# A change to a kernel

A Trainium2 kernel in Tile for eight cores. Each change is traced through the code before it is run; then its result is given, and at the end why.

## The inputs

From the reference program:

~~~python
kernel_name = 'mk_perceiver_d1_seqx_r4_56fbec'
~~~

The reference program's inputs, by name, type and shape, before any split over the cores:

~~~text
x: bfloat16 [128, 32, 256]
ctx_1024: bfloat16 [128, 257, 256]
L0_xattn_Wq: bfloat16 [256, 256]
L0_xattn_bq: bfloat16 [256]
L0_xattn_Wk: bfloat16 [256, 256]
L0_xattn_bk: bfloat16 [256]
L0_xattn_Wv: bfloat16 [256, 256]
L0_xattn_bv: bfloat16 [256]
L0_xattn_Wo: bfloat16 [256, 256]
L0_xattn_bo: bfloat16 [256]
L0_attn_in_w: bfloat16 [512, 256]
L0_attn_in_b: bfloat16 [512]
L0_attn_conv_w: bfloat16 [512, 1, 3]
L0_attn_conv_b: bfloat16 [512]
L0_attn_x_proj_w: bfloat16 [80, 512]
L0_attn_x_proj_b: bfloat16 [80]
L0_attn_dt_w: bfloat16 [512, 64]
L0_attn_dt_b: bfloat16 [512]
L0_attn_A_log: bfloat16 [512, 16]
L0_attn_D_param: bfloat16 [512]
L0_attn_out_w: bfloat16 [256, 512]
L0_attn_out_b: bfloat16 [256]
L0_ffn_w_gate: bfloat16 [1024, 256]
L0_ffn_w_up: bfloat16 [1024, 256]
L0_ffn_w_down: bfloat16 [256, 1024]
~~~

## The kernel

This version passes the check below.

~~~python
import concourse.bass as bass
from concourse import mybir
_BF = mybir.dt.bfloat16
_F16 = mybir.dt.float16
_F32 = mybir.dt.float32
_A = mybir.AluOpType
_F = mybir.ActivationFunctionType
_X = mybir.AxisListType.X
def input_shard_spec():
    ax = ("core_a", "core_b", "hbm")
    return {"x": (ax, None, None), "ctx_1024": (ax, None, None)}
def kernel(tc, ins, outs):
    nc = tc.nc
    x, ctx, out = ins["x"], ins["ctx_1024"], outs[0]
    V, S, G, T, D = nc.vector, nc.scalar, nc.gpsimd, nc.tensor, nc.sync
    NB, L, C = 16, 32, 256
    NT = 4
    with (
        tc.sbuf_pool(name="cst", bufs=1) as cp,
        tc.sbuf_pool(name="wk", bufs=2) as wp,
        tc.psum_pool(name="ps", bufs=2) as pp,
        tc.tile_pool(name="dr", bufs=1, space=bass.MemoryType.DRAM) as dp,
    ):
        pA_cm = tc.sbuf_pool(name="pA", bufs=1)
        pA = pA_cm.__enter__()
        def sa(shape, dt, name):
            return pA.tile(shape, dt, name=name)
        def sb(shape, dt, name):
            return cp.tile(shape, dt, name=name)
        def pbank(name="mm", bufs=5):
            return pp.tile([128, 512], _F32, name=name, tag=name, bufs=bufs)
        def ptr(name="tp", dt=_BF, bufs=3):
            return pp.tile([128, 1024], dt, name=name, tag="tp", bufs=bufs)
        def ldw(eng, name, key, pat, shape, mk=sa, **kw):
            t = mk(shape, _BF, name)
            eng.dma_start(out=t[:], in_=ins[key].rearrange(pat, **kw))
            return t
        ms = tc.manual_schedule()
        ms.__enter__()
        x_sb = sa([128, NT, C], _BF, "x_sb")
        xna = sa([128, NT, C], _BF, "xna")
        xnv = x.rearrange("(g b) l c -> (b l) g c", b=4)
        for k in range(2):
            (S, D)[k].dma_start(out=xna[:, k * 2:k * 2 + 2, :], in_=xnv[:, k * 2:k * 2 + 2, :])
        ident = sb([128, 128], _BF, "ident")
        G.memset(ident[:], 1.0)
        G.affine_select(out=ident[:], in_=ident[:], pattern=[[-1, 128]], compare_op=_A.is_equal,
                        fill=0.0, base=0, channel_multiplier=1)
        half = sb([128, 4], _F32, "half")
        G.memset(half[:], -0.5)
        wq = ldw(S, "wq", "L0_xattn_Wq", "(k p) c -> p k c", [128, 2, C], p=128)
        wk = ldw(S, "wkk", "L0_xattn_Wk", "(k p) c -> p k c", [128, 2, C], p=128)
        ctx_sb = sa([128, NB, 2, C], _BF, "ctx_sb")
        for g in range(4):
            D.dma_start(out=ctx_sb[:, g * 4:(g + 1) * 4],
                        in_=ctx[g * 4:(g + 1) * 4, 0:256, :].rearrange("b (p j) c -> p b j c", j=2))
        ctl = sa([16, C], _BF, "ctl")
        sm = sb([128, 104], _BF, "sm")
        with nc.allow_non_contiguous_dma(reason="small bias columns"):
            G.dma_start(out=sm[:, 92:94], in_=ins["L0_xattn_bq"].rearrange("(k p) -> p k", p=128))
        G.dma_start(out=ctl[:], in_=ctx[:, 256, :])
        G.dma_start(out=sm[:, 0:64], in_=ins["L0_attn_A_log"].rearrange("(p k) n -> p (k n)", k=4))
        G.dma_start(out=sm[:, 64:76], in_=ins["L0_attn_conv_w"].rearrange("(p k) o w -> p (k o w)", k=4))
        xv = x.rearrange("b (t l) c -> l b t c", t=NT)
        for l in range(8):
            (S if l < 2 else D).dma_start(out=x_sb[l * 16:(l + 1) * 16, :, :], in_=xv[l])
        wo = ldw(D, "wo", "L0_xattn_Wo", "(k p) c -> p k c", [128, 2, C], p=128)
        wv = ldw(D, "wv", "L0_xattn_Wv", "(k p) c -> p k c", [128, 2, C], p=128)
        inw = ldw(D, "inw", "L0_attn_in_w", "(p k) c -> p k c", [128, 4, C], k=4)
        xpw = ldw(D, "xpw", "L0_attn_x_proj_w", "a b -> a b", [80, 512])
        dtw = ldw(D, "dtw", "L0_attn_dt_w", "(p k) c -> p k c", [128, 4, 64], k=4)
        outw = ldw(D, "outw", "L0_attn_out_w", "(k p) d -> p k d", [128, 2, 512], mk=sb, p=128)
        wg = ldw(D, "wg", "L0_ffn_w_gate", "(p k) c -> p k c", [128, 8, C], mk=sb, k=8)
        wu = ldw(D, "wu", "L0_ffn_w_up", "(p k) c -> p k c", [128, 8, C], mk=sb, k=8)
        wd = ldw(D, "wd", "L0_ffn_w_down", "(k p) i -> p k i", [128, 2, 1024], mk=sb, p=128)
        def ln_bn(src):
            st = wp.tile([128, 6], _F32, name="st", tag="st", bufs=4)
            V.bn_stats(st[:], src)
            return st
        def ln_stats(src, k, mvt):
            V.bn_aggr(mvt[:, k, :], ln_bn(src)[:])
        def ln_rstd(mvt, rs, a, b):
            V.tensor_scalar(rs[:, a:b], mvt[:, a:b, 1], 1e-5, None, _A.add)
            G.tensor_tensor(rs[:, a:b], rs[:, a:b], half[:, a:b], _A.pow)
        xnT = sa([128, 2, 512], _BF, "xnT")
        mva = sa([128, NT, 2], _F32, "mva")
        rsa = sa([128, NT], _F32, "rsa")
        ctl128 = sa([128, C], _BF, "ctl128")
        V.memset(ctl128[:], 0.0)
        sts = [ln_bn(xna[:, t, :]) for t in range(NT)]
        for t in range(NT):
            V.bn_aggr(mva[:, t, :], sts[t][:])
        ln_rstd(mva, rsa, 0, NT)
        q = G
        q.dma_start(out=sm[:, 76:80], in_=ins["L0_attn_in_b"].rearrange("(p k) -> p k", k=4))
        q.dma_start(out=sm[:, 80:84], in_=ins["L0_attn_conv_b"].rearrange("(p k) -> p k", k=4))
        q.dma_start(out=sm[:, 84:88], in_=ins["L0_attn_dt_b"].rearrange("(p k) -> p k", k=4))
        q.dma_start(out=sm[:, 88:92], in_=ins["L0_attn_D_param"].rearrange("(p k) -> p k", k=4))
        with nc.allow_non_contiguous_dma(reason="small bias columns"):
            q.dma_start(out=sm[:, 94:96], in_=ins["L0_xattn_bv"].rearrange("(k p) -> p k", p=128))
            q.dma_start(out=sm[0:80, 96:97], in_=ins["L0_attn_x_proj_b"].rearrange("(p o) -> p o", o=1))
        ctlb = sa([128, 4, C], _BF, "ctlb")
        for b in range(4):
            G.dma_start(out=ctlb[b * 32:(b + 1) * 32, :, :],
                        in_=ctx.rearrange("(g b) s c -> b s g c", b=4)[b, 256:257].broadcast_to([32, 4, C]))
        bob = sa([128, C], _BF, "bob")
        q.dma_start(out=bob[:], in_=ins["L0_xattn_bo"].rearrange("(o c) -> o c", o=1).broadcast_to([128, C]))
        oub = sb([128, C], _BF, "oub")
        q.dma_start(out=oub[:], in_=ins["L0_attn_out_b"].rearrange("(o c) -> o c", o=1).broadcast_to([128, C]))
        identh = sb([128, 128], _F16, "identh")
        G.tensor_copy(identh[:], ident[:])
        onesf = sb([128, 128], _F32, "onesf")
        G.memset(onesf[:], 1.0)
        hp = sa([128, 4, 34 * 16], _BF, "hp")
        for h in range(4):
            G.memset(hp[:, h, 0:16], 0.0)
            G.memset(hp[:, h, 33 * 16:34 * 16], 0.0)
        dtT = sb([80, 4, 128], _BF, "dtT")
        G.memset(dtT[:], 0.0)
        neg192 = sb([128, 1], _F32, "neg192")
        G.memset(neg192[:], -192.0)
        neg1536 = sb([128, 1], _F32, "neg1536")
        G.memset(neg1536[:], -1536.0)
        def w4(dst, pt):
            return dst
        m1 = sa([128, 2, C], _BF, "m1")
        ps = pbank()
        for k in range(2):
            for o in range(2):
                T.matmul(ps[:, k * 256:(k + 1) * 256], wq[:, o, k * 128:(k + 1) * 128], wk[:, o, :],
                         start=(o == 0), stop=(o == 1))
        S.activation(m1[:].rearrange("p k c -> p (k c)"), ps[:], _F.Copy, scale=1.0 / 16.0)
        ctT = sa([128, 2, NB, 258], _BF, "ctT")
        def ctx_tr(b2, eng):
            pt = ptr()
            ptv = pt[:].rearrange("p (k b j t) -> p k b j t", k=2, b=2, j=2)
            for k in range(2):
                for b in range(2):
                    for j in range(2):
                        T.transpose(ptv[:, k, b, j, :], ctx_sb[:, b2 * 2 + b, j, k * 128:(k + 1) * 128], ident[:])
            pt4 = pt[:].rearrange("p (k b s) -> p k b s", k=2, b=2)
            if eng is V:
                V.tensor_copy(ctT[:, :, b2 * 2:b2 * 2 + 2, 0:256], pt4)
            else:
                S.activation(ctT[:, :, b2 * 2:b2 * 2 + 2, 0:256], pt4, _F.Copy)
        ctx_tr(0, S)
        ctx_tr(1, S)
        pt = ptr()
        ptv = pt[:].rearrange("p (k t) -> p k t", k=2)
        for t in range(NT):
            xn = pA.tile([128, C], _BF, name="xn", tag="xn", bufs=4)
            V.tensor_scalar(xn[:], xna[:, t, :], mva[:, t, 0:1], rsa[:, t:t + 1], _A.subtract, _A.mult)
            for k in range(2):
                T.transpose(ptv[:, k, t * 128:(t + 1) * 128], xn[:, k * 128:(k + 1) * 128], ident[:])
        V.tensor_copy(xnT[:, 0, :], pt[:, 0:512])
        S.activation(xnT[:, 1, :], pt[:, 512:1024], _F.Copy)
        xnTl = sa([128, 2, 512], _BF, "xnTl")
        qb = sb([128, 2], _F32, "qb")
        ps = pbank()
        for k in range(2):
            for o in range(2):
                T.matmul(ps[:, k:k + 1], wk[:, o, k * 128:(k + 1) * 128], sm[:, 92 + o:93 + o],
                         start=(o == 0), stop=(o == 1))
        V.tensor_scalar(qb[:], ps[:, 0:2], 1.0 / 16.0, None, _A.mult)
        ctx_tr(2, V)
        qT = sa([128, 2, 512], _BF, "qT")
        for k in range(2):
            ps = pbank()
            for c in range(2):
                T.matmul(ps[:], m1[:, c, k * 128:(k + 1) * 128], xnT[:, c, :], start=(c == 0), stop=(c == 1))
            if k == 0:
                S.activation(qT[:, k, :], ps[:], _F.Identity, bias=qb[:, k:k + 1])
            else:
                V.tensor_scalar(qT[:, k, :], ps[:], qb[:, k:k + 1], None, _A.add)
        ctx_tr(3, S)
        V.tensor_copy(ctl128[0:16, :], ctl[:])
        pt = ptr()
        for k in range(2):
            T.transpose(pt[:, k * 128:(k + 1) * 128], ctl128[:, k * 128:(k + 1) * 128], ident[:])
        for k in range(2):
            V.tensor_copy(ctT[:, k, :, 256], pt[:, k * 128:k * 128 + 16])
        sf = sb([128, 104], _F32, "sf")
        V.tensor_copy(sf[:, 0:96], sm[:, 0:96])
        V.tensor_copy(sf[0:80, 96:97], sm[0:80, 96:97])
        negA = sb([128, 64], _F32, "negA")
        S.activation(negA[:], sf[:, 0:64], _F.Exp)
        G.tensor_scalar(negA[:], negA[:], -1.0, 0.0, _A.mult, _A.add)
        xb = sa([128, NT, C], _F32, "xb")
        for t in range(NT):
            G.tensor_tensor(xb[:, t, :], x_sb[:, t, :], bob[:], _A.add)
        diag = sb([128, 12, 128], _BF, "diag")
        diagA = sb([128, 64, 128], _BF, "diagA")
        attT = sa([128, 2, 512], _BF, "attT")
        P, sr, PT, at, lt = [], [], [], [], []
        for g in range(4):
            ps = pbank()
            for b in range(4):
                for k in range(2):
                    T.matmul(ps[b * 32:(b + 1) * 32, 0:257],
                             qT[:, k, (g * 4 + b) * 32:(g * 4 + b + 1) * 32],
                             ctT[:, k, g * 4 + b, 0:257], start=(k == 0), stop=(k == 1),
                             tile_position=(0, b * 32))
            if g < 2:
                ctx_tr(g * 2 + 4, V)
                ctx_tr(g * 2 + 5, S)
            nm = sa([128, 1], _F32, "nm%d" % g)
            V.tensor_reduce(nm[:], ps[:, 0:257], _X, _A.max, negate=True)
            P.append(sa([128, 258], _BF, "P%d" % g))
            sr.append(sa([128, 2], _F32, "sr%d" % g))
            S.activation(P[g][:, 0:257], ps[:, 0:257], _F.Exp, bias=nm[:], accum_out=sr[g][:, 0:1])
        woT = sa([128, 2, C], _BF, "woT")
        wovT = sa([128, 2, C], _BF, "wovT")
        bvb = sa([128, 2, 128], _BF, "bvb")
        def base(t):
            ps = pbank()
            tl = slice(t * 128, (t + 1) * 128)
            for k in range(2):
                T.matmul(ps[:, 0:256], bvb[:, k, :], woT[:, k, :], start=(k == 0), stop=False)
            for k in range(2):
                T.matmul(ps[:, 0:256], xnTl[:, k, tl], woT[:, k, :], start=False, stop=(k == 1))
            V.tensor_tensor(xb[:, t, :], ps[:, 0:256], xb[:, t, :], _A.add)
        def pt_stage(g):
            pt = ptr()
            for j in range(2):
                T.transpose(pt[:, j * 128:(j + 1) * 128], P[g][:, j * 128:(j + 1) * 128], ident[:])
            PT.append(pA.tile([128, 2, 128], _BF, name="PT", tag="PT", bufs=4))
            V.tensor_copy(PT[g][:].rearrange("p j t -> p (j t)"), pt[:, 0:256])
            V.tensor_copy(sr[g][:, 1:2], P[g][:, 256:257])
            V.reciprocal(sr[g][:, 0:1], sr[g][:, 0:1])
            V.tensor_tensor(sr[g][:, 1:2], sr[g][:, 1:2], sr[g][:, 0:1], _A.mult)
            lt.append(pA.tile([128, C], _BF, name="lt", tag="lt", bufs=4))
            G.tensor_scalar(lt[g][:], ctlb[:, g, :], sr[g][:, 1:2], 1.0, _A.mult, _A.mult)
        def av_stage(g):
            ps2 = pbank()
            for b in range(4):
                for j in range(2):
                    T.matmul(ps2[b * 32:(b + 1) * 32, 0:256], PT[g][:, j, b * 32:(b + 1) * 32],
                             ctx_sb[:, g * 4 + b, j, :], start=(j == 0), stop=(j == 1),
                             tile_position=(0, b * 32))
            at.append(pA.tile([128, C], _BF, name="at", tag="at", bufs=4))
            V.scalar_tensor_tensor(at[g][:], ps2[:, 0:256], sr[g][:, 0:1], lt[g][:], _A.mult, _A.add)
        def at_stage(g):
            pt = ptr()
            for k in range(2):
                T.transpose(pt[:, k * 128:(k + 1) * 128], at[g][:, k * 128:(k + 1) * 128], ident[:])
            S.activation(attT[:].rearrange("p k (l b) -> p k b l", b=16)[:, :, g * 4:(g + 1) * 4, :],
                         pt[:, 0:256].rearrange("p (k b l) -> p k b l", k=2, b=4), _F.Copy)
        asum = sb([128, 8], _F32, "asum")
        ws = sb([128, 8], _F32, "ws")
        wgT = sb([128, 2, 1024], _BF, "wgT")
        wuT = sb([128, 2, 1024], _BF, "wuT")
        wdT = sb([128, 8, C], _BF, "wdT")
        owT = sb([128, 4, C], _BF, "owT")
        def q_abs(i):
            jnk = wp.tile([128, 1024], _BF, name="jnk", tag="gs")
            wf = (wg, wu, wd)[i][:].rearrange("p k c -> p (k c)")
            for k in range(2):
                S.activation(jnk[:], wf[:, k * 1024:(k + 1) * 1024], _F.Abs, accum_out=asum[:, k * 3 + i:k * 3 + i + 1])
        def q_scale():
            ps = pbank()
            for k in range(2):
                T.matmul(ps[:, 0:3], onesf[:], asum[:, k * 3:k * 3 + 3], start=(k == 0), stop=(k == 1))
            V.tensor_scalar(ws[:, 0:3], ps[:, 0:3], 1.0 / 262144.0, 1e-5, _A.mult, _A.max)
            V.reciprocal(ws[:, 3:6], ws[:, 0:3])
            V.tensor_scalar(ws[:, 0:3], ws[:, 0:3], 1.0 / 127.0, None, _A.mult)
        def q_round(i, eng):
            tb = (wg, wu, wd)[i][:].rearrange("p k c -> p (k c)")
            eng.tensor_scalar(tb, tb, ws[:, 3 + i:4 + i], 192.0, _A.mult, _A.add)
            V.tensor_scalar(tb, tb, 193.0, 191.0, _A.min, _A.max)
        def q_tr(i, c, eng):
            tb = (wg, wu, wd)[i][:].rearrange("p k c -> p (k c)")
            pt = ptr()
            if i < 2:
                dst = (wgT, wuT)[i][:, c, :]
                for k in range(8):
                    T.transpose(pt[:, k * 128:(k + 1) * 128], tb[:, k * 256 + c * 128:k * 256 + (c + 1) * 128], ident[:])
            else:
                tbv = tb.rearrange("p (o i k) -> p o k i", o=2, k=8)
                dst = wdT[:, c * 4:(c + 1) * 4, :].rearrange("p k c -> p (k c)")
                for k in range(4):
                    for o in range(2):
                        T.transpose(pt[:, k * 256 + o * 128:k * 256 + (o + 1) * 128], tbv[:, o, c * 4 + k, :], ident[:])
            if eng is V:
                V.tensor_scalar(dst, pt[:], -192.0, None, _A.add)
            else:
                S.activation(dst, pt[:], _F.Identity, bias=neg192[:])
        def mkdiagA(a, b, eng):
            for k in range(a, b):
                if eng is S:
                    S.activation(diagA[:, k, :], ident[:], _F.Copy, scale=negA[:, k:k + 1])
                else:
                    eng.tensor_scalar(diagA[:, k, :], ident[:], negA[:, k:k + 1], 1.0, _A.mult, _A.mult)
        pt = ptr()
        for m in range(2):
            for o in range(2):
                T.transpose(pt[:, m * 256 + o * 128:m * 256 + (o + 1) * 128], wo[:, o, m * 128:(m + 1) * 128], ident[:])
        S.activation(woT[:].rearrange("p k c -> p (k c)"), pt[:, 0:512], _F.Copy)
        for m in range(2):
            V.tensor_copy(bvb[:, m, :], sm[:, 94 + m:95 + m].broadcast_to([128, 128]))
        ps = pbank()
        for c in range(2):
            for m in range(2):
                T.matmul(ps[:, c * 256:(c + 1) * 256], wv[:, m, c * 128:(c + 1) * 128], woT[:, m, :],
                         start=(m == 0), stop=(m == 1))
        S.activation(wovT[:].rearrange("p k c -> p (k c)"), ps[:], _F.Copy)
        G.tensor_copy(xnTl[:, 0, :].rearrange("p (l b) -> p b l", b=16), xnT[:, 0, :].rearrange("p (b l) -> p b l", b=16))
        G.tensor_copy(xnTl[:, 1, :].rearrange("p (l b) -> p b l", b=16), xnT[:, 1, :].rearrange("p (b l) -> p b l", b=16))
        q_abs(0)
        pt_stage(0)
        pt_stage(1)
        pt_stage(2)
        av_stage(0)
        pt_stage(3)
        av_stage(1)
        at_stage(0)
        av_stage(2)
        at_stage(1)
        av_stage(3)
        base(0)
        base(1)
        at_stage(2)
        base(2)
        base(3)
        at_stage(3)
        for k in range(4):
            for w in range(3):
                G.tensor_scalar(diag[:, k * 3 + w, :], ident[:], sf[:, 64 + k * 3 + w:65 + k * 3 + w], 1.0, _A.mult, _A.mult)
        q_abs(1)
        q_abs(2)
        mkdiagA(0, 6, G)
        x1 = sb([128, NT, C], _F32, "x1")
        xn1T = sa([128, 2, 512], _BF, "xn1T")
        def spin(n):
            ps = pbank()
            for _ in range(n):
                T.matmul(ps[:], ident[:], xnT[:, 0, :], start=True, stop=True)
        mvb = sa([128, NT, 2], _F32, "mvb")
        rsb = sa([128, NT], _F32, "rsb")
        for t in range(NT):
            ps = pbank()
            tl = slice(t * 128, (t + 1) * 128)
            for k in range(2):
                T.matmul(ps[:, 0:256], attT[:, k, tl], wovT[:, k, :], start=(k == 0), stop=(k == 1))
            V.tensor_tensor(x1[:, t, :], ps[:, 0:256], xb[:, t, :], _A.add)
            if t:
                sts[t - 1] = ln_bn(x1[:, t - 1, :])
            if t > 1:
                V.bn_aggr(mvb[:, t - 2, :], sts[t - 2][:])
            if t == 3:
                ln_rstd(mvb, rsb, 0, 2)
        sts[3] = ln_bn(x1[:, 3, :])
        V.bn_aggr(mvb[:, 2, :], sts[2][:])
        V.bn_aggr(mvb[:, 3, :], sts[3][:])
        ln_rstd(mvb, rsb, 2, 4)
        spin(4)
        inwT = sa([128, 2, 4, 128], _BF, "inwT")
        pt = ptr()
        ptv = pt[:].rearrange("p (k h d) -> p k h d", k=2, h=4)
        for k in range(2):
            for h in range(4):
                T.transpose(ptv[:, k, h, :], inw[:, h, k * 128:(k + 1) * 128], ident[:])
        S.activation(inwT[:].rearrange("p k h d -> p (k h d)"), pt[:], _F.Copy)
        q_scale()
        mkdiagA(6, 64, G)
        xpT = sb([128, 4, 80], _BF, "xpT")
        pt = ptr()
        for h in range(4):
            T.transpose(pt[:, h * 128:h * 128 + 80],
                        xpw[:].rearrange("a (p k) -> a k p", k=4)[:, h, :], ident[0:80, 0:80])
        V.tensor_copy(xpT[:], pt[:, 0:512].rearrange("p (h a) -> p h a", h=4)[:, :, 0:80])
        pt = ptr()
        for h in range(4):
            T.transpose(pt[0:64, h * 128:(h + 1) * 128], dtw[:, h, :], ident[:])
        V.tensor_copy(dtT[0:64].rearrange("p h d -> p (h d)"), pt[0:64, 0:512])
        pt1 = ptr()
        ptv = pt1[:].rearrange("p (k t) -> p k t", k=2)
        for t in range(NT):
            xn = pA.tile([128, C], _BF, name="xn1", tag="xn", bufs=4)
            V.tensor_scalar(xn[:], x1[:, t, :], mvb[:, t, 0:1], rsb[:, t:t + 1], _A.subtract, _A.mult)
            for k in range(2):
                T.transpose(ptv[:, k, t * 128:(t + 1) * 128], xn[:, k * 128:(k + 1) * 128], ident[:])
        V.tensor_copy(xn1T[:, 0, :], pt1[:, 0:512])
        S.activation(xn1T[:, 1, :], pt1[:, 512:1024], _F.Copy)
        uT = sb([128, 4, 512], _BF, "uT")
        def inproj(h):
            ps = pbank()
            for k in range(2):
                T.matmul(ps[:], inwT[:, k, h, :], xn1T[:, k, :], start=(k == 0), stop=(k == 1))
            if h % 2:
                V.tensor_scalar(hp[:, h, 16:16 + 512], ps[:], sf[:, 76 + h:77 + h], None, _A.add)
            else:
                S.activation(hp[:, h, 16:16 + 512], ps[:], _F.Identity, bias=sf[:, 76 + h:77 + h])
        def conv(h):
            ps = pbank()
            for w in range(3):
                T.matmul(ps[:], diag[:, h * 3 + w, :], hp[:, h, w * 16:w * 16 + 512], start=(w == 0), stop=(w == 2))
            S.activation(uT[:, h, :], ps[:], _F.Silu, bias=sf[:, 80 + h:81 + h])
        inproj(0)
        inproj(1)
        q_round(0, V)
        inproj(2)
        conv(0)
        inproj(3)
        q_round(1, V)
        conv(1)
        conv(2)
        conv(3)
        xd = sb([80, 512], _BF, "xd")
        ps = pbank()
        for h in range(4):
            T.matmul(ps[0:80, :], xpT[:, h, :], uT[:, h, :], start=(h == 0), stop=(h == 3))
        V.tensor_scalar(xd[:], ps[0:80, :], sf[0:80, 96:97], None, _A.add)
        Bd = dp.tile([512, 16], _BF, name="Bd")
        Bdv = Bd[:].rearrange("(l n) b -> n l b", n=16)
        D.dma_start(out=Bdv, in_=xd[64:80, :].rearrange("n (l b) -> n l b", b=16))
        Bbc = sb([128, L * 256], _BF, "Bbc")
        for i in range(4):
            D.dma_start(out=Bbc[:, i * 2048:(i + 1) * 2048],
                        in_=Bd[i * 128:(i + 1) * 128, :].rearrange("(o a) b -> o (a b)", o=1).broadcast_to([128, 2048]))
        de = sb([128, 4, 512], _BF, "de")
        du = sb([128, 4, 512], _BF, "du")
        uD = sb([128, 4, 512], _BF, "uD")
        for h in range(4):
            ps = pbank()
            T.matmul(ps[:], dtT[:, h, :], xd[:], start=True, stop=True)
            S.activation(de[:, h, :], ps[:], _F.Softplus, bias=sf[:, 84 + h:85 + h])
            V.tensor_tensor(du[:, h, :], de[:, h, :], uT[:, h, :], _A.mult)
        for h in range(4):
            G.tensor_scalar(uD[:, h, :], uT[:, h, :], sf[:, 88 + h:89 + h], 1.0, _A.mult, _A.mult)
        for t in range(NT):
            G.tensor_tensor(x1[:, t, :], x1[:, t, :], oub[:], _A.add)
        pA_cm.__exit__(None, None, None)
        pB_cm = tc.sbuf_pool(name="pB", bufs=1, reuse_waits="tile")
        pB = pB_cm.__enter__()
        dq = [pB.tile([128, 8, 4, 16, 16], _F16, name="dA%d" % t, tag="dA", bufs=2) for t in range(NT)]
        cq = [pB.tile([128, 8, 4, 16, 16], _BF, name="cc%d" % t, tag="cc", bufs=3) for t in range(NT)]
        mine = [sb([128, C], _BF, "mine%d" % t) for t in range(NT)]
        mvc = sb([128, NT, 2], _F32, "mvc")
        rsc = sb([128, NT], _F32, "rsc")
        def exps(t):
            for h in range(4):
                for ng in range(4):
                    ps = pbank()
                    for n in range(4):
                        T.matmul(ps[:, n * 128:(n + 1) * 128], diagA[:, h * 16 + ng * 4 + n, :],
                                 de[:, h, t * 128:(t + 1) * 128], start=True, stop=True)
                    S.activation(dq[t][:, :, h, ng * 4:(ng + 1) * 4, :].rearrange("p l n b -> p n l b"),
                                 ps[:].rearrange("p (n l b) -> p n l b", n=4, l=8), _F.Exp)
        def dbu(eng, l):
            eng.tensor_tensor(
                cq[l // 8][:, l % 8],
                Bbc[:, l * 256:(l + 1) * 256].rearrange("p (o n b) -> p o n b", o=1, n=16).broadcast_to([128, 4, 16, 16]),
                du[:].rearrange("p h (l o b) -> p h l o b", o=1, b=16)[:, :, l].broadcast_to([128, 4, 16, 16]), _A.mult)
        def step(l):
            t, p = l // 8, l - 1
            tms = []
            for k in range(2):
                tm = wp.tile([128, 2, 16, 16], _BF, name="tm%d" % k, tag="tm%d" % k, bufs=2)
                V.tensor_tensor(tm[:], dq[t][:, l % 8, k * 2:k * 2 + 2], cq[p // 8][:, p % 8, k * 2:k * 2 + 2], _A.mult)
                tms.append(tm)
            for k in range(2):
                V.tensor_tensor(cq[t][:, l % 8, k * 2:k * 2 + 2], cq[t][:, l % 8, k * 2:k * 2 + 2], tms[k][:], _A.add)
        nps = {}
        def nsum(t, q):
            if q == 0:
                nps[t] = pbank()
            o = nps[t][:, q * 128:(q + 1) * 128]
            T.matmul(o, ident[:], uD[:].rearrange("p h (l b) -> p h l b", b=16)[:, :, t * 8 + q * 2:t * 8 + q * 2 + 2, :],
                     start=True, stop=False)
            for n in range(16):
                T.matmul(o, ident[:], cq[t][:, q * 2:q * 2 + 2, :, n, :].rearrange("p l h b -> p h l b"),
                         start=False, stop=(n == 15))
        def ffn(t):
            ps = nps[t]
            yT = wp.tile([128, 4, 128], _BF, name="yT", tag="yT")
            S.activation(yT[:].rearrange("p h (q m) -> p h q m", q=4), ps[:].rearrange("p (q h m) -> p h q m", q=4, h=4), _F.Copy)
            ps = pbank()
            for h in range(4):
                T.matmul(ps[:, 0:256], yT[:, h, :], owT[:, h, :], start=(h == 0), stop=(h == 3))
            yield 0
            x2 = wp.tile([128, C], _F32, name="x2", tag="x2", bufs=4)
            V.tensor_tensor(x2[:], ps[:, 0:256], x1[:, t, :], _A.add)
            ln_stats(x2[:], t, mvc)
            V.tensor_scalar(rsc[:, t:t + 1], mvc[:, t, 1:2], 1e-5, None, _A.add)
            G.tensor_tensor(rsc[:, t:t + 1], rsc[:, t:t + 1], half[:, 0:1], _A.pow)
            xn = wp.tile([128, C], _F32, name="xn2", tag="xn2")
            V.tensor_scalar(xn[:], x2[:], mvc[:, t, 0:1], None, _A.subtract)
            am = wp.tile([128, 4], _F32, name="am", tag="am")
            V.tensor_reduce(am[:, 0:1], xn[:], _X, _A.max, apply_absolute_value=True)
            yield 1
            V.tensor_scalar(am[:, 0:1], am[:, 0:1], rsc[:, t:t + 1], 1e-5, _A.mult, _A.max)
            V.reciprocal(am[:, 1:2], am[:, 0:1])
            V.tensor_scalar(am[:, 1:2], am[:, 1:2], rsc[:, t:t + 1], 127.0, _A.mult, _A.mult)
            xq = wp.tile([128, C], _F16, name="xq", tag="xq")
            V.tensor_scalar(xq[:], xn[:], am[:, 1:2], 1536.0, _A.mult, _A.add)
            sg = wp.tile([128, 2], _F32, name="sg", tag="sg")
            V.tensor_scalar(sg[:], ws[:, 0:2], am[:, 0:1], None, _A.mult)
            pt = ptr(dt=_F16)
            for k in range(2):
                T.transpose(pt[:, k * 128:(k + 1) * 128], xq[:, k * 128:(k + 1) * 128], identh[:])
            yield 2
            xqT = wp.tile([128, 2, 128], _BF, name="xqT", tag="xqT")
            V.tensor_scalar(xqT[:].rearrange("p k t -> p (k t)"), pt[:, 0:256], -1536.0, None, _A.add)
            gs = wp.tile([128, 1024], _BF, name="gs", tag="gs")
            hr = wp.tile([128, 1024], _BF, name="hr", tag="hr")
            pu = []
            us = wp.tile([128, 1024], _BF, name="us", tag="us", bufs=1)
            for i in range(2):
                ps = pbank()
                for k in range(2):
                    T.matmul(ps[:], xqT[:, k, :], wgT[:, k, i * 512:(i + 1) * 512], start=(k == 0), stop=(k == 1))
                S.activation(gs[:, i * 512:(i + 1) * 512], ps[:], _F.Silu, scale=sg[:, 0:1])
                ps = pbank()
                for k in range(2):
                    T.matmul(ps[:], xqT[:, k, :], wuT[:, k, i * 512:(i + 1) * 512], start=(k == 0), stop=(k == 1))
                if t == NT - 1:
                    pu.append(ps[:])
                else:
                    S.activation(us[:, i * 512:(i + 1) * 512], ps[:], _F.Copy)
                    pu.append(us[:, i * 512:(i + 1) * 512])
            yield 3
            ah = wp.tile([128, 4], _F32, name="ah", tag="ah")
            for i in range(2):
                V.tensor_tensor(hr[:, i * 512:(i + 1) * 512], pu[i], gs[:, i * 512:(i + 1) * 512], _A.mult)
                V.tensor_reduce(ah[:, i:i + 1], hr[:, i * 512:(i + 1) * 512], _X, _A.max, apply_absolute_value=True)
            yield 4
            V.tensor_scalar(ah[:, 0:1], ah[:, 0:1], ah[:, 1:2], sg[:, 1:2], _A.max, _A.mult)
            V.tensor_scalar(ah[:, 0:1], ah[:, 0:1], 1e-5, None, _A.max)
            V.reciprocal(ah[:, 1:2], ah[:, 0:1])
            V.tensor_scalar(ah[:, 1:2], ah[:, 1:2], sg[:, 1:2], 127.0, _A.mult, _A.mult)
            hq = wp.tile([128, 1024], _F16, name="hq", tag="hq")
            V.tensor_scalar(hq[:], hr[:], ah[:, 1:2], 1536.0, _A.mult, _A.add)
            V.tensor_scalar(ah[:, 2:3], ah[:, 0:1], ws[:, 2:3], None, _A.mult)
            hqT = wp.tile([128, 8, 128], _BF, name="hqT", tag="hqT")
            hqv = hq[:].rearrange("p (k i) -> p k i", k=8)
            pts = []
            for j in range(2):
                pt = ptr(dt=_F16)
                pts.append(pt)
                for k in range(4):
                    T.transpose(pt[:, k * 128:(k + 1) * 128], hqv[:, j * 4 + k, :], identh[:])
            yield 5
            hd = hqT[:].rearrange("p k t -> p (k t)")
            if t == NT - 1:
                V.tensor_scalar(hd[:, 0:512], pts[0][:, 0:512], -1536.0, None, _A.add)
            else:
                S.activation(hd[:, 0:512], pts[0][:, 0:512], _F.Identity, bias=neg1536[:])
            S.activation(hd[:, 512:1024], pts[1][:, 0:512], _F.Identity, bias=neg1536[:])
            ps = pbank()
            for k in range(8):
                T.matmul(ps[:, 0:256], hqT[:, k, :], wdT[:, k, :], start=(k == 0), stop=(k == 7))
            yield 6
            V.scalar_tensor_tensor(mine[t][:], ps[:, 0:256], ah[:, 2:3], x2[:], _A.mult, _A.add)
            yield 7
        exps(0)
        for l in range(5):
            dbu(V, l)
        q_tr(0, 0, V)
        q_tr(0, 1, V)
        q_tr(1, 0, S)
        q_tr(1, 1, S)
        pt = ptr()
        for h in range(4):
            for o in range(2):
                T.transpose(pt[:, h * 256 + o * 128:h * 256 + (o + 1) * 128],
                            outw[:, o, :].rearrange("a (p k) -> a k p", k=4)[:, h, :], ident[:])
        S.activation(owT[:].rearrange("p h c -> p (h c)"), pt[:], _F.Copy)
        for t in range(1, 2):
            exps(t)
        q_round(2, V)
        q_tr(2, 0, S)
        q_tr(2, 1, S)
        ld = 5
        offs = (2, 3, 4, 6, 7, 8, 10)
        fs = {}
        for l in range(1, L):
            step(l)
            while ld < min(L, 6 + int(l * 1.05)):
                dbu(G, ld)
                ld += 1
            if l % 2 == 1:
                nsum(l // 8, (l % 8) // 2)
            if l % 8 == 7:
                t = l // 8
                fs[t] = ffn(t)
                next(fs[t])
                if t + 2 < NT:
                    exps(t + 2)
            for t in range(NT - 1):
                e = l - (t * 8 + 7)
                if e in offs:
                    next(fs[t])
        for e in range(25, 45):
            for t in range(NT):
                if t < NT - 1 and 31 - (t * 8 + 7) >= 99:
                    continue
                k = L - 1 + (e - 24) - (t * 8 + 7)
                if k in offs:
                    next(fs[t])
        ms.__exit__(None, None, None)
        every = [dp.tile([8, 16, 8, C], _BF, name="ev%d" % t) for t in range(NT)]
        ov = out.rearrange("b (t l) c -> b t (l c)", t=NT)
        with tc.collective(replica_groups=[list(range(8))], shared_outs=[e[:] for e in every], sems=NT) as cc_:
            inc = [cc_.remote_dma_broadcast_einops(every[t][:], mine[t][:], remote_sem=cc_.sems[t], repeat="R (l b) f -> S R b l f", sizes={"b": 16})
                   for t in range(NT)]
            for t in range(NT):
                cc_.wait_inc(cc_.sems[t], inc[t], acquire=[every[t][:]])
        for t in range(NT):
            D.dma_start(out=ov[:, t], in_=every[t][:].rearrange("r b l c -> (r b) (l c)"))
        pB_cm.__exit__(None, None, None)
~~~

## The check

Each version is built for the chip and then run in the instruction-level simulator with its race detector on. The run must end, and the outputs must be finite and agree with the reference within bounds. A version can fail by a data race, a semaphore race, a deadlock, NaN or inf, wrong values, a read of memory that it has not written, or a refusal by the build. The simulator fills memory that was never written with NaN and refuses most reads of bytes that still belong to an earlier tile. Tile gives a tile its slot at its first write; tiles of one tag take their slots in the order in which the code first writes them, while other ready work may be reordered; a deadlock over slots is found when the kernel is built.

## Change 1, to the kernel above

~~~diff
--- before.py
+++ after.py
@@ -571,11 +571,11 @@
         q_tr(2, 0, S)
         q_tr(2, 1, S)
         ld = 5
-        offs = (2, 3, 4, 6, 7, 8, 10)
+        offt = ((3, 5, 6, 9, 10, 11, 13), (3, 5, 6, 9, 10, 11, 13), (3, 4, 5, 7, 8, 9, 10), (1, 2, 3, 4, 5, 6, 7))
         fs = {}
         for l in range(1, L):
             step(l)
-            while ld < min(L, 6 + int(l * 1.05)):
+            while ld < min(L, 6 + int(l * 0.65) if l <= 8 else 11 + int((l - 8) * 0.95)):
                 dbu(G, ld)
                 ld += 1
             if l % 2 == 1:
@@ -588,14 +588,14 @@
                     exps(t + 2)
             for t in range(NT - 1):
                 e = l - (t * 8 + 7)
-                if e in offs:
+                if e in offt[t]:
                     next(fs[t])
         for e in range(25, 45):
             for t in range(NT):
                 if t < NT - 1 and 31 - (t * 8 + 7) >= 99:
                     continue
                 k = L - 1 + (e - 24) - (t * 8 + 7)
-                if k in offs:
+                if k in offt[t]:
                     next(fs[t])
         ms.__exit__(None, None, None)
         every = [dp.tile([8, 16, 8, C], _BF, name="ev%d" % t) for t in range(NT)]
~~~

### Trace

1. The diff, hunk by hunk.
 - `offs` becomes `offt`, four 7-entry tuples. It sets when `next(fs[t])` runs, so it moves first writes and last reads of `wp` tags (`us`, `gs`, `hr`, `ah`, `sg`, ...) and of PSUM tags `mm` (5) and `tp` (3).
 - The `dbu` bound becomes `6 + int(l * 0.65) if l <= 8 else 11 + int((l - 8) * 0.95)`, capped by `L`. It touches tag `cc` (3 slots), `Bbc` and `du`.
 - The two `if k/e in offs` tests now index `offt[t]`.

2. Generator counts. Each `ffn(t)` yields 0..7: one `next` at `l % 8 == 7`, seven more from a 7-entry tuple.
 - t=0 advances at l = 10, 12, 13, 16, 17, 18, 20.
 - t=1 advances at l = 18, 20, 21, 24, 25, 26, 28.
 - t=2 advances at l = 26, 27, 28, 30, 31; the tail loop has k = 8+(e-24), so e=25 and e=26 give 9 and 10.
 - t=3 has k = e-24, so e = 25..31 give 1..7.
 Every generator reaches `yield 7` and none is called an eighth time in the loops. All four `mine[t]` are written.

3. Do the wider gaps make a slot wait on a later reader?
 - `us` has one slot. It is written on the third call of an offset tuple and read on the fourth: t=0 l=13 to 16, t=1 l=21 to 24, t=2 l=28 to 30. No overlap.
 - `ah` lives from call 4 to call 7: 16–20, 24–28, 30–33, then from 35. `sg` lives 12–17, 20–25, 27–31, then from 33. Both fit two slots, and `hr` is shorter.
 - `tp`: one `pt` at 12–13, 20–21, 27–28 and 33–34; two `pts` at 17–18, 25–26, 31–32 and 36–37. At most two are held across yields, leaving one of three.
 - `mm`: at l=17 the held banks are `nps[2]` and ffn(1)'s projection `ps`; at l=18 ffn(0)'s last `ps` joins as ffn(1)'s is read. For t=3, two `pu` banks are held 34–35, after t=2 ended at 33. Never five held across a yield.
 `exps(2)` at l=7 runs with ffn(0)'s `ps` held until l=10 instead of l=9, with the same set of tiles allocated at that point. The question closes without a cycle.

4. `dbu` against `step`. `step(l)` contains `V.tensor_tensor(cq[t][:, l % 8, ...], cq[t][:, l % 8, ...], tms[k][:], _A.add)`, so it reads row l%8, whose only initial writer is `dbu(eng, l)`. The while loop runs after `step(l)`, so at the end of trip l `ld` must be at least l+2.
 - Before the loop `ld = 5`, rows 0..4 written.
 - l=1: bound 6, `dbu(5)`. l=4: 6+2=8. l=7: 6+4=10. l=8: 6+5=11, need 10.
 - l=9: 11+0=11, need 11. l=10: 11+1=12, need 12. l=15: 11+6=17, need 17. There is no slack left.

5. The last trips. With m = l-8 the need is int(0.95m) >= m-1, that is 0.05m <= 1, so it holds up to m=20.
 - l=28, m=20: 19.0 gives 30, need 30; `dbu(29)` is issued. If the product rounded below 19 it would fail one trip sooner; in doubles it rounds to 19.0.
 - l=29, m=21: 19.95 gives 19, bound 30. `ld` is already 30, so nothing is issued; need 31.
 - `step(30)` therefore reads `cq[3][:, 6, ...]` before `dbu(G, 30)`, which comes only at the end of trip 30 (20.9, bound 31).
 - l=31: `step(31)` reads row 7 before `dbu(31)` (21.85, bound 32).
 The old bound at l=29 was 6+30, capped to 32, so both rows were written long before.

6. Could another line write rows 6 and 7 of `cq[3]` earlier? Only `dbu` and `step`'s add write `cq`; the add reads its own destination first. Tile records dependencies from program order, so `dbu(30)` becomes a later write ordered after the read; nothing can hoist it ahead. So this is not a race.

7. What do those bytes hold? Tag `cc` has `bufs=3`, so `cq[3]` takes a recycled slot, that of `cq[0]`, at its first write, `dbu(24)`, issued in trip l=23 (14.25, bound 25). `cq[0]` was last read in `step(8)` (`p=7`), so the slot is free and no deadlock arises. Row 6 of the new tile was never written; its bytes still belong to `cq[0]`. The simulator refuses such a read.

8. Weighing. Slot and bank lifetimes close. The ordering in step 5 fails on every schedule: `step(30)` reads row 6 of `cq[3]`, unwritten under that tile. If the stale data were let through, `dbu(30)` would then overwrite the state and values would be wrong, but the refused read comes first. The forecast is a read of another tile's leftover data.

Verdict before the run: it reads memory that it has not written, or goes out of bounds (chance of passing: 3 in 100).

### Result

The version read memory that it had not written, or went out of bounds.

~~~text
concourse.bass_interp.WorkerFailure: Worker process crashed during simulation: 1 (exit code 1), 3 (exit code 1), 5 (exit code 1), 8 (exit code 1)
Worker 1 raised RuntimeError: Attempt to read data for sbuf tensor cc3_830 (id: 119) accessed memory that's potentially conflicting with
- cc0_827 (line 436, id: 116)
(The other workers' errors are in this exception's `raised`, and on stderr.)
~~~

## Trying a fix

Steps 5 and 7 found this. The message's `cc3_830` is `cq[3]`, and `cc0_827` is the earlier owner of its recycled slot. The new `while ld` bound lags behind `step`; a floor of `l + 2` supplies rows 30 and 31 and keeps the slower pace elsewhere.

~~~diff
--- before.py
+++ after.py
@@ -576,5 +576,5 @@
         for l in range(1, L):
             step(l)
-            while ld < min(L, 6 + int(l * 0.65) if l <= 8 else 11 + int((l - 8) * 0.95)):
+            while ld < min(L, max(l + 2, 6 + int(l * 0.65) if l <= 8 else 11 + int((l - 8) * 0.95))):
                 dbu(G, ld)
                 ld += 1
~~~

Trip 29 now reaches bound 31 and issues `dbu(G, 30)` before `step(30)`; trip 30 reaches 32 and issues `dbu(G, 31)` before `step(31)`. Earlier trips already meet `l + 2`, so their issue order and the first write of `cq[3]` in trip 23 stay. No tile is added. A slot or bank cycle from `offt` would have stopped the build of change 1, which reached the simulator; a recount also finds at most three `mm` banks held across yields, and every generator finishes. Chance of passing: 93 in 100.

The patched version passed the check.

The pass confirms that the floor `l + 2` closes the fault, and that the slots and banks close with `offt` kept; the patched version was not run on a chip. It is a cure: rows 30 and 31 are now written before their steps. It gives up only the lag of `dbu` in trips 29 and 30, where the floor binds.

## Why change 1 failed

The rule is in the code: after trip l, up to l=30, `ld` must be at least l+2, because `step(l + 1)` adds into a row that only `dbu` fills first. The original bound reaches 32 at l=25 and protected these rows.

A chip's output would be wrong (not run): `dbu(30)` and `dbu(31)` overwrite rows 6 and 7 after their steps, so the recurrence term is lost before `nsum(3, 3)` sums them.

The trace in hindsight. Step 5 decided it, and its bounds recount correctly; step 7 holds on the slot. One step has false words. Step 2: "none is called an eighth time in the loops"; each generator gets eight `next` calls there, one at `l % 8 == 7` and seven from its tuple, and none a ninth, so its conclusion that all four `mine[t]` are written stands. The slot and bank claims of step 3 recount correctly, and the patched version keeps `offt`, so its question about a slot cycle is answered: that version built and ran.

To carry over. When a producer's lead over a consumer is throttled by a fractional rate, compute the bound at the last trips, where the shortfall of a rate below one can have grown past the starting lead, and compare it with the next row read.
